# Zero and selector pads of the stacked q/k buffers for batches 1 and 2: filled by SBUF-to-SBUF DMA from slot 0 instead of by GpSimd, with new semaphores and waits

A Trainium2 kernel in raw Bass, reviewed for correctness before it was run.

## The reference

~~~python
import numpy as np
import jax
import jax.numpy as jnp
def _softmax(x, axis=-1):
    return jax.nn.softmax(x, axis=axis)
def _gelu(x):
    return jax.nn.gelu(x, approximate=True)
def _silu(x):
    return jax.nn.silu(x)
def _sigmoid(x):
    return jax.nn.sigmoid(x)
def _layernorm(x, axis=-1, eps=1e-05):
    m = jnp.mean(x, axis=axis, keepdims=True)
    v = jnp.var(x, axis=axis, keepdims=True)
    return (x - m) / jnp.sqrt(v + eps)
def _scatter_add(tgt, idx, src, axis=0):
    return tgt.at[idx].add(src)
def _segment_sum(src, seg, n):
    return jax.ops.segment_sum(src, seg, n)
kernel_name = 'mk_flamingo_gated_d1_seqx_r8_03339c'
def setup_inputs(seed: int=0):
    np.random.seed(seed)
    _w = jnp.asarray
    def _rec_inputs():
        import jax
        import jax.numpy as jnp
        _rk = jax.random.key(seed)
        x = -0.0003929 + 0.9999 * jax.random.normal(jax.random.fold_in(_rk, 1), (4, 256, 128), jnp.float32)
        _lenS = 256 - jax.random.randint(jax.random.fold_in(_rk, 7), (4,), 0, max(1, 256 // 4) + 1, jnp.int32)
        _lenS2 = 512 - jax.random.randint(jax.random.fold_in(_rk, 8), (4,), 0, max(1, 512 // 4) + 1, jnp.int32)
        _ctx_768P = jax.random.normal(jax.random.fold_in(_rk, 11), (4, 16, 96), jnp.float32)
        _ctx_768c = jax.random.dirichlet(jax.random.fold_in(_rk, 511), 0.3 * jnp.ones((16,), jnp.float32), (4, 512))
        _ctx_768t = jnp.einsum('bsk,bkd->bsd', _ctx_768c, _ctx_768P)
        _ctx_768t = _ctx_768t * jax.lax.rsqrt(jnp.mean(jnp.square(_ctx_768t)) + 1e-12) * 0.953939
        ctx_768 = -7.36909e-05 + 0.999899 * (_ctx_768t + 0.3 * jax.random.normal(jax.random.fold_in(_rk, 611), (4, 512, 96), jnp.float32))
        _g = jax.random.normal(jax.random.fold_in(_rk, 9001), (2, 1), jnp.float32)
        _g = jnp.sign(_g) * jnp.maximum(jnp.abs(_g), 1.0) + (_g == 0) * 1.0
        g_xattn = _g[0]
        g_ffn = _g[1]
        return (x, ctx_768, g_xattn, g_ffn)
    x, ctx_768, g_xattn, g_ffn = _rec_inputs()
    def _L0_xattn_setup():
        import jax, jax.numpy as jnp
        import numpy as np
        IMG_DIM, TXT_DIM, HID = (128, 96, 128)
        B, LQ, LK = (8, 256, 256)
        key = jax.random.key(seed)
        ks = jax.random.split(key, 8)
        s_img = 1.0 / np.sqrt(IMG_DIM)
        s_txt = 1.0 / np.sqrt(TXT_DIM)
        return {'image_features': jax.random.normal(ks[0], (B, LQ, IMG_DIM), jnp.float32), 'text_features': jax.random.normal(ks[1], (B, LK, TXT_DIM), jnp.float32), 'Wq': jax.random.uniform(ks[2], (IMG_DIM, HID), jnp.float32, -s_img, s_img), 'bq': jax.random.uniform(ks[3], (HID,), jnp.float32, -s_img, s_img), 'Wk': jax.random.uniform(ks[4], (TXT_DIM, HID), jnp.float32, -s_txt, s_txt), 'bk': jax.random.uniform(ks[5], (HID,), jnp.float32, -s_txt, s_txt), 'Wv': jax.random.uniform(ks[6], (TXT_DIM, HID), jnp.float32, -s_txt, s_txt), 'bv': jax.random.uniform(ks[7], (HID,), jnp.float32, -s_txt, s_txt)}
    _L0_xattn_all = _L0_xattn_setup()
    _L0_xattn_in = {k: v for k, v in _L0_xattn_all.items() if k in ('Wq', 'bq', 'Wk', 'bk', 'Wv', 'bv')}
    del _L0_xattn_all
    def _L0_ffn_setup():
        import jax, jax.numpy as jnp
        import numpy as np
        D_MODEL = 128
        N_HEADS = 16
        D_HEAD = D_MODEL // N_HEADS
        N_EXPERTS = 8
        TOP_K = 2
        D_FF = 256
        EPS = 1e-06
        def rmsnorm(x, w):
            return x * jax.lax.rsqrt(jnp.mean(x * x, axis=-1, keepdims=True) + EPS) * w
        def swiglu(x, w_gate, w_up, w_down):
            return jax.nn.silu(x @ w_gate) * (x @ w_up) @ w_down
        key = jax.random.key(seed)
        ks = jax.random.split(key, 16)
        s = 0.02
        B, S = (2, 256)
        return {'X': jax.random.normal(ks[0], (B, S, D_MODEL), dtype=jnp.float32), 'norm1_w': jnp.ones((D_MODEL,), jnp.float32), 'norm2_w': jnp.ones((D_MODEL,), jnp.float32), 'wq': jax.random.normal(ks[1], (D_MODEL, D_MODEL), jnp.float32) * s, 'wk': jax.random.normal(ks[2], (D_MODEL, D_MODEL), jnp.float32) * s, 'wv': jax.random.normal(ks[3], (D_MODEL, D_MODEL), jnp.float32) * s, 'wo': jax.random.normal(ks[4], (D_MODEL, D_MODEL), jnp.float32) * s, 'router_w': jax.random.normal(ks[5], (D_MODEL, N_EXPERTS), jnp.float32) * s, 'sh_gate': jax.random.normal(ks[6], (D_MODEL, D_FF), jnp.float32) * s, 'sh_up': jax.random.normal(ks[7], (D_MODEL, D_FF), jnp.float32) * s, 'sh_down': jax.random.normal(ks[8], (D_FF, D_MODEL), jnp.float32) * s, 'e_gate': jax.random.normal(ks[9], (N_EXPERTS, D_MODEL, D_FF), jnp.float32) * s, 'e_up': jax.random.normal(ks[10], (N_EXPERTS, D_MODEL, D_FF), jnp.float32) * s, 'e_down': jax.random.normal(ks[11], (N_EXPERTS, D_FF, D_MODEL), jnp.float32) * s}
    _L0_ffn_all = _L0_ffn_setup()
    _L0_ffn_in = {k: v for k, v in _L0_ffn_all.items() if k in ('norm1_w', 'norm2_w', 'wq', 'wk', 'wv', 'wo', 'router_w', 'sh_gate', 'sh_up', 'sh_down', 'e_gate', 'e_up', 'e_down')}
    del _L0_ffn_all
    return {'x': x, 'ctx_768': ctx_768, 'g_xattn': g_xattn, 'g_ffn': g_ffn, 'L0_xattn_Wq': _L0_xattn_in['Wq'], 'L0_xattn_bq': _L0_xattn_in['bq'], 'L0_xattn_Wk': _L0_xattn_in['Wk'], 'L0_xattn_bk': _L0_xattn_in['bk'], 'L0_xattn_Wv': _L0_xattn_in['Wv'], 'L0_xattn_bv': _L0_xattn_in['bv'], 'L0_ffn_norm1_w': _L0_ffn_in['norm1_w'], 'L0_ffn_norm2_w': _L0_ffn_in['norm2_w'], 'L0_ffn_wq': _L0_ffn_in['wq'], 'L0_ffn_wk': _L0_ffn_in['wk'], 'L0_ffn_wv': _L0_ffn_in['wv'], 'L0_ffn_wo': _L0_ffn_in['wo'], 'L0_ffn_router_w': _L0_ffn_in['router_w'], 'L0_ffn_sh_gate': _L0_ffn_in['sh_gate'], 'L0_ffn_sh_up': _L0_ffn_in['sh_up'], 'L0_ffn_sh_down': _L0_ffn_in['sh_down'], 'L0_ffn_e_gate': _L0_ffn_in['e_gate'], 'L0_ffn_e_up': _L0_ffn_in['e_up'], 'L0_ffn_e_down': _L0_ffn_in['e_down']}
def reference(x, ctx_768, g_xattn, g_ffn, L0_xattn_Wq, L0_xattn_bq, L0_xattn_Wk, L0_xattn_bk, L0_xattn_Wv, L0_xattn_bv, L0_ffn_norm1_w, L0_ffn_norm2_w, L0_ffn_wq, L0_ffn_wk, L0_ffn_wv, L0_ffn_wo, L0_ffn_router_w, L0_ffn_sh_gate, L0_ffn_sh_up, L0_ffn_sh_down, L0_ffn_e_gate, L0_ffn_e_up, L0_ffn_e_down):
    import jax
    import jax.numpy as jnp
    def _L0_xattn_ref(image_features, text_features, Wq, bq, Wk, bk, Wv, bv):
        import jax, jax.numpy as jnp
        import numpy as np
        IMG_DIM, TXT_DIM, HID = (128, 96, 128)
        B, LQ, LK = (8, 256, 256)
        query = jnp.einsum('bqi,ih->bqh', image_features, Wq) + bq
        key = jnp.einsum('bkt,th->bkh', text_features, Wk) + bk
        value = jnp.einsum('bkt,th->bkh', text_features, Wv) + bv
        scale = 1.0 / jnp.sqrt(jnp.asarray(HID, query.dtype))
        scores = jnp.einsum('bqh,bkh->bqk', query, key) * scale
        weights = jax.nn.softmax(scores, axis=-1)
        attended = jnp.einsum('bqk,bkh->bqh', weights, value)
        return attended
    def _L0_ffn_ref(X, norm1_w, norm2_w, wq, wk, wv, wo, router_w, sh_gate, sh_up, sh_down, e_gate, e_up, e_down):
        import jax, jax.numpy as jnp
        import numpy as np
        D_MODEL = 128
        N_HEADS = 16
        D_HEAD = D_MODEL // N_HEADS
        N_EXPERTS = 8
        TOP_K = 2
        D_FF = 256
        EPS = 1e-06
        def rmsnorm(x, w):
            return x * jax.lax.rsqrt(jnp.mean(x * x, axis=-1, keepdims=True) + EPS) * w
        def swiglu(x, w_gate, w_up, w_down):
            return jax.nn.silu(x @ w_gate) * (x @ w_up) @ w_down
        B, S, d = X.shape
        scale = 1.0 / jnp.sqrt(jnp.asarray(D_HEAD, X.dtype))
        h = rmsnorm(X, norm1_w)
        q = (h @ wq).reshape(B, S, N_HEADS, D_HEAD)
        k = (h @ wk).reshape(B, S, N_HEADS, D_HEAD)
        v = (h @ wv).reshape(B, S, N_HEADS, D_HEAD)
        scores = jnp.einsum('bshd,bthd->bhst', q, k) * scale
        attn = jax.nn.softmax(scores, axis=-1)
        ctx = jnp.einsum('bhst,bthd->bshd', attn, v).reshape(B, S, d)
        X = X + ctx @ wo
        h2 = rmsnorm(X, norm2_w).reshape(B * S, d)
        logits = h2 @ router_w
        probs = jax.nn.softmax(logits, axis=-1)
        topw, topi = jax.lax.top_k(probs, TOP_K)
        topw = jax.nn.softmax(topw, axis=-1)
        combine = jnp.sum(jax.nn.one_hot(topi, N_EXPERTS, dtype=h2.dtype) * topw[..., None], axis=1)
        shared = swiglu(h2, sh_gate, sh_up, sh_down)
        gate = jnp.einsum('td,edf->etf', h2, e_gate)
        up = jnp.einsum('td,edf->etf', h2, e_up)
        eout = jnp.einsum('etf,efd->etd', jax.nn.silu(gate) * up, e_down)
        spec = jnp.einsum('etd,te->td', eout, combine)
        moe_out = (shared + spec).reshape(B, S, d)
        return X + moe_out
    x = x + jnp.tanh(g_xattn[0]) * _L0_xattn_ref(_layernorm(x, axis=-1), ctx_768, L0_xattn_Wq, L0_xattn_bq, L0_xattn_Wk, L0_xattn_bk, L0_xattn_Wv, L0_xattn_bv)
    x = x + jnp.tanh(g_ffn[0]) * _L0_ffn_ref(_layernorm(x, axis=-1), L0_ffn_norm1_w, L0_ffn_norm2_w, L0_ffn_wq, L0_ffn_wk, L0_ffn_wv, L0_ffn_wo, L0_ffn_router_w, L0_ffn_sh_gate, L0_ffn_sh_up, L0_ffn_sh_down, L0_ffn_e_gate, L0_ffn_e_up, L0_ffn_e_down)
    return x
_drawn_inputs = setup_inputs
def setup_inputs(seed=0):
    import zlib
    import numpy as np
    out = dict(_drawn_inputs(seed))
    spreads = {'L0_ffn_norm1_w': (1.0, 0.6), 'L0_ffn_norm2_w': (1.0, 0.556)}
    factors = {'L0_xattn_bq': 8.0, 'L0_xattn_bk': 8.0, 'L0_ffn_wq': 8.0, 'L0_ffn_wk': 8.0}
    for name, (base, spread) in spreads.items():
        noise = np.random.default_rng([zlib.crc32(name.encode()), seed]).standard_normal(out[name].shape)
        drawn = base * np.exp(spread * noise) if base else spread * noise
        out[name] = jnp.asarray(drawn.astype(out[name].dtype))
    for name, factor in factors.items():
        out[name] = (out[name] * factor).astype(out[name].dtype)
    return out
~~~

## The kernel before

This version passed the check below.

Parts that the change does not touch are left out, as marked.

~~~python
from contextlib import ExitStack
import concourse.bass as bass
from concourse import mybir
ALU = mybir.AluOpType
ACT = mybir.ActivationFunctionType
AX_X = mybir.AxisListType.X
F32 = mybir.dt.float32
F32R = mybir.dt.float32r
I32 = mybir.dt.int32
P = 128
LN_EPS = 1e-5
RMS_EPS = 1e-6
LAG = 12
PV_LAG = LAG + 2
NSTACK = 3
M_STEPS = [("mT0", 8, 8), ("mT1", 16, 16)]
C_STEPS = [("uT0", 30, 30), ("uT1", 31, 31), ("cT", 33, 33), ("wo", 35, 35), ("square", 36, 36), ("h2", 37, 37),
           ("h2T", 40, 40), ("router", 42, 42)]
ROUTE_STEPS = [("route_exp1", 42, 42), ("route_top", 44, 44), ("route_exp2", 44, 44), ("route_weights", 45, 45)]
FIRST_STEPS = """f0 g0 xn0 f1 z0 q0 g1 s0 xn1 s1 p0 f2 q1 o0 p1 s2 g2 o1 s3 n0 p2 xn2 h0 o2 k0 p3 t0
                 q2 o3 s4 n1 w0 f3 s5 h1""".split()
MIXED_STEPS = {0: "p4", 1: "k1 g3", 2: "z1 o4", 3: "p5 xn3", 4: "o5", 5: "q3 n2", 6: "s6", 7: "h2 s7", 8: "p6 w1", 9: "k2 o6 z2 m0", 10: "p7",
               11: "o7", 12: "n3 m1", 14: "h3", 15: "m2 m3", 17: "k3", 18: "m4", 27: "c3", 31: "w2", 42: "m5 m6 m7 m8", 47: "w3"}
BANKS = {"turn": (0, 1, 6), "proj": (2, 3, 7), "sum": (4, 5), "misc": (4, 5)}
EARLY_AT = {47: 1, 62: 1}
EARLY_FROM, EARLY_EVERY = 64, 2
WARM = 11
NEP = 6
NRAW = 2
def bank_uses(kinds, uses):
    place, taken, count = {}, {}, {}
    for n, (kind, use) in enumerate(uses):
        bank = min(kinds[kind], key=lambda i: taken.get(i, i - 8))
        place[use] = (bank, count.get(bank, 0))
        taken[bank], count[bank] = n, count.get(bank, 0) + 1
    return place
def flamingo_block(nc, x_tiles, ctx_T, attn_w, ffn_w, expert_w, out, NB, L):
    D = x_tiles.shape[2]
    KROWS, _, LK = ctx_T.shape
    KD = attn_w.shape[1] - 3 * D - 3
    DC = KD - 1
    NEXP, _, EW = expert_w.shape
    NE = NEXP - 1
    FF = EW // 3
    NT = NB * L // P
    TB = L // P
    KC = LK // P
    DH = 8
    NH = D // DH
    NQ = NH // 4
    SCALE_X = float(D) ** -0.5
    SCALE_H = float(DH) ** -0.5
    NHEADS = NB * NH
    NG = NH // 2
    NSEL = 96
# ... lines 56 to 59 left out
    for b in range(NB):
        steps = M_STEPS + C_STEPS + (ROUTE_STEPS if b % 2 else [])
        for step, fill, read in steps:
            fill_at.setdefault(16 * b + fill, []).append((step, b))
            read_at.setdefault(16 * b + read, []).append((step, b))
    SLOTS_A = max(read_at) + 1
    dense = [(0, 0), (0, 1)] + [(e, b) for b in range(2) for e in range(1, NEXP)]
    dense += [(e, b) for b in range(2, NB) for e in range(NEXP)]
    ND = len(dense)
# ... lines 69 to 72 left out
    def item(n):
        return [("up", n)] + ([("down", n - 1)] if n else [])
    for i in range(SLOTS_A):
        order.append(("a", i))
        order += [step_of(text) for text in MIXED_STEPS.get(i, "").split()]
        if i in EARLY_AT or i >= EARLY_FROM and (i - EARLY_FROM) % EARLY_EVERY == 0:
            order += item(begun)
            if i <= last_exp:
# ... lines 81 to 86 left out
    for stage, i in order:
# ... lines 88 to 103 left out
        if stage == "a":
            if i < NHEADS:
                uses.append(("turn", ("max", i)))
            if 0 <= i - LAG < NHEADS:
                uses.append(("proj", ("exp", i - LAG)))
            if 0 <= i - PV_LAG < NHEADS and (i - PV_LAG) % 4 == 3:
                uses.append(("sum", ("pv", (i - PV_LAG) // 4)))
            for step, b in fill_at.get(i, []):
# ... lines 112 to 121 left out
    with ExitStack() as ctx:
        def sb(name, shape, dt=F32):
            return ctx.enter_context(nc.sbuf_tensor(name, shape, dt))
        def sem(name):
            return ctx.enter_context(nc.semaphore(name))
        banks = [ctx.enter_context(nc.psum_tensor(f"bank{i}", [P, 512], F32)) for i in range(8)]
        filled = [sem(f"filled{i}") for i in range(8)]
        emptied = [sem(f"emptied{i}") for i in range(8)]
        ident = sb("ident", [P, P])
        tg = sb("tg", [P, 2])
        attn_s = sb("attn_s", [P, 3 * D + KD + 3])
# ... lines 133 to 158 left out
        neg_half = sb("neg_half", [P, 2, TB])
        ms2 = sb("ms2", [P, NT])
        split = sb("split", [P, 2, 2, 2, L], F32R)
        vh = sb("vh", [P, 2 * TB, NH, 32])
        q_st = sb("q_st", [P, NSTACK, NG, L], F32R)
        k_st = sb("k_st", [P, NSTACK, NH, L], F32R)
        h2hl = split[:].rearrange("p n h q s -> p (n h q s)").rearrange("p (h s) -> p h s", h=2)
        h2hi, h2lo = h2hl[:, 0], h2hl[:, 1]
        mxs = sb("mxs", [P, 2, TB, NSEL])
        ep = sb("ep", [P, NEP, TB, L])
        u = early[:, 2 * NB * LK:2 * NB * LK + NQ * L].rearrange("p (g s) -> p g s", g=NQ)
        rden = sb("rden", [P, TB, NH])
        cn = sb("cn", [P, TB, NH, DH])
        cT = sb("cT", [D, L])
        h2 = sb("h2", [P, TB, D])
        h2T = early[:, 2 * NB * LK + NQ * L:2 * NB * LK + NQ * L + 2 * L].rearrange("p (n s) -> p n s", n=2)
        rt = sb("rt", [P, 12, NT, NE])
        rs = sb("rs", [P, 12, NT])
        widx = sb("widx", [P, NE])
        cw = sb("cw", [P, NT, NE])
        raw = sb("raw", [P, NRAW, 2, FF])
        down_s = sb("down_s", [P, 2, NEXP * D])
        whi, wlo = sb("whi", [D, NEXP * 2 * FF], F32R), sb("wlo", [D, NEXP * 2 * FF], F32R)
        warm = whi[:, (NEXP - 1) * 2 * FF:]
        ld_x = [sem(f"ld_x{i}") for i in range(2)]
        ld_ctx = [sem(f"ld_ctx{i}") for i in range(2)]
        ld_attn, ld_ffn = sem("ld_attn"), sem("ld_ffn")
        ld_raw, ld_down = [sem(f"ld_raw{e}") for e in range(NRAW)], [sem(f"ld_down{e}") for e in range(NEXP)]
        out_stored = sem("out_stored")
        pool_step, dve_step = sem("pool_step"), sem("dve_step")
        ident_ready, tg_ready, xb_ready = sem("ident_ready"), sem("tg_ready"), sem("xb_ready")
        router_ready, vh_ready, mxs_ready = sem("router_ready"), sem("vh_ready"), sem("mxs_ready")
        pads_ready, picks_ready = sem("pads_ready"), sem("picks_ready")
        stacked = [sem(f"stacked{b}") for b in range(NB)]
        xn_ready, hs_ready, hi_ready = sem("xn_ready"), sem("hs_ready"), sem("hi_ready")
        nb_ready = sem("nb_ready")
        norm1_in, norm1_out, norm2_in, norm2_out, norm3_out = (
            sem("norm1_in"), sem("norm1_out"), sem("norm2_in"), sem("norm2_out"), sem("norm3_out"))
        ms2_ready, h2_ready, h2s_ready, w_split = sem("ms2_ready"), sem("h2_ready"), sem("h2s_ready"), sem("w_split")
        tanh_ready, warm_ready, bqk_ready = sem("tanh_ready"), sem("warm_ready"), sem("bqk_ready")
        route_in, route_exp = sem("route_in"), sem("route_exp")
        def b_of(use):
            return banks[place[use][0]]
        def may_fill(eng, use):
            bank, before = place[use]
            if before:
                eng.wait_ge(emptied[bank], before)
        def full(use):
            return filled[place[use][0]]
        def is_full(eng, use):
            bank, before = place[use]
            eng.wait_ge(filled[bank], before + 1)
        def free(use):
            return emptied[place[use][0]]
        def is_read(eng, use):
            bank, before = place[use]
            eng.wait_ge(emptied[bank], before + 1)
        def k_slot(h):
            return (h % 2) * NG + h // 2
        block = ctx.enter_context(nc.Block())
        def load_expert(sp, e):
            if e >= NRAW:
                sp.wait_ge(w_split, e - NRAW + 1)
            sp.dma_start(raw[:, e % NRAW].rearrange("p k f -> p (k f)"),
                         expert_w[e, :, 0:2 * FF]).then_inc(ld_raw[e % NRAW], 16)
            sp.dma_start(down_s[:, :, e * D:(e + 1) * D],
                         expert_w[e, :, 2 * FF:3 * FF].rearrange("p (f d) -> p f d", f=2)).then_inc(ld_down[e], 16)
        def stack(eng, b, heads):
            s = b % NSTACK
            eng.wait_ge(hi_ready, b + 1)
            is_read(eng, ("qk2", b))
            if b >= NSTACK:
                is_full(eng, ("exp", NH * (b - NSTACK + 1) - 1))
            for p in heads:
                for a in range(2):
                    for c in range(2):
                        r = 32 * p + 16 * a + 8 * c
                        for qk, part, stack in ((0, a, q_st[r:r + 8, s]), (1, c, k_st[r:r + 8, s, p * NG:(p + 1) * NG])):
                            rows = split[64 * p:64 * p + 64, b % 2, part, qk, :].bitcast(F32)
                            eng.dma_start(stack.bitcast(F32), rows).then_inc(stacked[b], 16)
        @block.sync
        def _(sp):
            sp.dma_start(attn_s[:], attn_w).then_inc(ld_attn, 16)
            sp.dma_start(xs[:, 0:4], x_tiles[:, 0:4]).then_inc(ld_x[0], 16)
            sp.dma_start(ctxT[:, 0:1], ctx_T[:, 0:1]).then_inc(ld_ctx[0], 16)
            sp.dma_start(xs[:, 4:8], x_tiles[:, 4:8]).then_inc(ld_x[1], 16)
            sp.dma_start(ctxT[:, 1:4], ctx_T[:, 1:4]).then_inc(ld_ctx[1], 16)
            sp.dma_start(ffn_s[:], ffn_w).then_inc(ld_ffn, 16)
            for e in range(NRAW):
                load_expert(sp, e)
            stack(sp, 0, (0,))
            for b in range(1, NSTACK):
                stack(sp, b, (0, 1))
            for e in range(NRAW, 5):
                load_expert(sp, e)
            stack(sp, NSTACK, (0, 1))
            for e in range(5, NEXP):
                load_expert(sp, e)
            for b in range(NB):
                is_read(sp, ("down", max(n for n, it in enumerate(dense) if it[1] == b)))
                sp.dma_start(out[:, TB * b:TB * (b + 1)], x1[:, TB * b:TB * (b + 1)]).then_inc(out_stored, 16)
            sp.wait_ge(out_stored, 16 * NB)
        @block.gpsimd
        def _(pool):
            done = [0]
            def step(ins):
                done[0] += 1
                ins.then_inc(pool_step, 1)
                pool.wait_ge(pool_step, done[0])
            step(nc.gpsimd.memset(ident[:], 0.0))
            nc.gpsimd.affine_select(out=ident[:], in_=ident[:], compare_op=ALU.not_equal, fill=1.0, base=0,
                                    pattern=[[-1, P]], channel_multiplier=1).then_inc(ident_ready, 1)
            step(nc.gpsimd.memset(neg_half[:], -0.5))
            nc.gpsimd.memset(router_pad[:], 0.0).then_inc(pool_step, 1)
            for i in range(NE):
                last = nc.gpsimd.memset(widx[:, i:i + 1], float(NE - i))
            last.then_inc(pool_step, 1)
            done[0] += 2
            pool.wait_ge(ident_ready, 1)
            pool.wait_ge(pool_step, done[0])
            def norm1(b):
                ts = slice(b * TB, (b + 1) * TB)
                pool.wait_ge(norm1_in, b + 1)
                nc.gpsimd.tensor_tensor(small[:, 8, ts], small[:, 0, ts], neg_half[:, 0], ALU.pow).then_inc(norm1_out, 1)
            def norm2(b):
                ts = slice(b * TB, (b + 1) * TB)
                pool.wait_ge(norm2_in, b + 1)
                nc.gpsimd.tensor_tensor(small[:, 5:7, ts], small[:, 3:5, ts], neg_half[:], ALU.pow).then_inc(norm2_out, 1)
            def norm3(b):
                ts = slice(b * TB, (b + 1) * TB)
                pool.wait_ge(ms2_ready, TB * (b + 1))
                step(nc.gpsimd.tensor_scalar(small[:, 7, ts], ms2[:, ts], RMS_EPS, None, ALU.add))
                nc.gpsimd.tensor_tensor(small[:, 11, ts], small[:, 7, ts], neg_half[:, 0], ALU.pow).then_inc(norm3_out, 1)
            def clear_pads(s):
                words = k_st[:, s].bitcast(F32)
                step(nc.gpsimd.memset(words[0:32, NG:], 0.0))
                step(nc.gpsimd.memset(words[32:64, :NG], 0.0))
                picks = ident[64:NSEL, 64:64 + NH].rearrange("r (g p) -> r p g", p=2)
                for p in range(2):
                    if s > 0:
                        step(nc.gpsimd.tensor_copy(k_st[64:NSEL, s, p * NG:(p + 1) * NG, :],
                                                   picks[:, p].unsqueeze(2).broadcast_to([32, NG, L])))
                nc.gpsimd.memset(q_st[64:NSEL, s].bitcast(F32), 0.0).then_inc(pads_ready, 1)
                pool.wait_ge(pads_ready, s + 1)
            def clear_maxima(b):
                is_full(pool, ("exp", NH * (b - NSTACK + 1) - 1))
                pool.wait_ge(w_split, 5)
                nc.gpsimd.memset(q_st[64:NSEL, b % NSTACK].bitcast(F32), 0.0).then_inc(pads_ready, 1)
                pool.wait_ge(pads_ready, b + 1)
            def add_bias(b):
                pool.wait_ge(ld_x[b // 2], 16)
                pool.wait_ge(xn_ready, b + 1)
                xb = xs[:, b * TB:(b + 1) * TB, :]
                nc.gpsimd.tensor_tensor(xb, xb, bv_row.unsqueeze(1).broadcast_to([P, TB, D]),
                                        ALU.add).then_inc(xb_ready, 1)
            def split_weights(e):
                pool.wait_ge(ld_raw[e % NRAW], 16 * (e // NRAW + 1))
                if e == NEXP - 1:
                    is_full(pool, ("fold", 0))
                ws = slice(e * 2 * FF, (e + 1) * 2 * FF)
                words = raw[:, e % NRAW].rearrange("p k f -> p (k f)")
                step(nc.gpsimd.tensor_copy(whi[:, ws], words))
                nc.gpsimd.tensor_tensor(wlo[:, ws], words, whi[:, ws].bitcast(F32), ALU.subtract).then_inc(w_split, 1)
            def split_h2(b):
                is_read(pool, ("h2T", b))
                if b == 0:
                    pool.wait_ge(stacked[2], 256)
                    pool.wait_ge(stacked[3], 256)
                hs = slice(b * L, (b + 1) * L)
                step(nc.gpsimd.tensor_copy(h2hi[:, hs], h2T[:, b % 2, :]))
                nc.gpsimd.tensor_tensor(h2lo[:, hs], h2T[:, b % 2, :], h2hi[:, hs].bitcast(F32),
                                        ALU.subtract).then_inc(h2s_ready, 1)
            def tables():
                nc.gpsimd.memset(mxs[:], 0.0).then_inc(mxs_ready, 1)
                step(nc.gpsimd.memset(vh[:], 0.0))
                nc.gpsimd.memset(vh[:, :, :, DH:DH + 1], 1.0).then_inc(vh_ready, 1)
                pool.wait_ge(ld_ffn, 16)
                nc.gpsimd.tensor_copy(router_pad[:, 0:NE], router_s).then_inc(router_ready, 1)
            for stage, i in order:
                if stage == "f":
                    norm1(i)
                elif stage == "g":
                    if i == 0:
                        pool.wait_ge(ld_attn, 16)
                        pool.wait_ge(tg_ready, 1)
                        step(nc.gpsimd.tensor_scalar(bv_row, bv_row, tg[:, 0:1], None, ALU.mult))
                    add_bias(i)
                elif stage == "o" and i % TB == TB - 1:
                    norm2(i // TB)
                elif stage == "z":
                    if i > 0:
                        pool.wait_ge(norm1_out, 3)
                        pool.wait_ge(xb_ready, 3)
                        pool.wait_ge(norm2_out, 1)
                        pool.wait_ge(router_ready, 1)
                    clear_pads(i)
                elif stage == "t":
                    tables()
                elif stage == "m":
                    split_weights(i)
                elif stage == "c":
                    clear_maxima(i)
                elif stage == "a":
                    for kind, b in read_at.get(i, []):
                        if kind == "square":
                            norm3(b)
                        if kind == "h2T":
                            split_h2(b)
        @block.scalar
        def _(act):
            act.wait_ge(ld_attn, 16)
            nc.scalar.activation(tg[:], gates, ACT.Tanh).then_inc(tg_ready, 1)
            is_full(act, ("fold", 0))
            nc.scalar.copy(bqk_s[:], b_of(("fold", 0))[0:KD, P:P + 1]).then_inc(bqk_ready, 1)
            nc.scalar.copy(Wqk_s[:], b_of(("fold", 0))[:, 0:KD]).then_inc(free(("fold", 0)), 1)
            def copy_picks(s):
                picks = ident[64:NSEL, 64:64 + NH].rearrange("r (g p) -> r p g", p=2)
                for p in range(2):
                    nc.scalar.copy(k_st[64:NSEL, s, p * NG:(p + 1) * NG, :],
                                   picks[:, p].unsqueeze(2).broadcast_to([32, NG, L])).then_inc(picks_ready, 1)
            act.wait_ge(ident_ready, 1)
            copy_picks(0)
            def v_out(b):
                is_full(act, ("v", b))
                nc.scalar.copy(vx[:, b * KC:(b + 1) * KC, :].rearrange("p c d -> p (c d)"),
                               b_of(("v", b))[:]).then_inc(free(("v", b)), 1)
            def x_exp(i):
                act.wait_ge(nb_ready, i + 1)
                if i >= 2:
                    is_full(act, ("pT", i - 2))
                nc.scalar.activation(probs[:, i % 2, :], b_of(("s", i))[:], ACT.Exp, bias=small[:, 1, i:i + 1],
                                     scale=SCALE_X, accum_out=small[:, 2, i:i + 1]).then_inc(free(("s", i)), 1)
            def x_turned(i):
                is_full(act, ("pT", i))
                if i >= 2:
                    is_full(act, ("o", i - 2))
                nc.scalar.copy(probsT[:, i % 2].rearrange("p c t -> p (c t)"),
                               b_of(("pT", i))[:]).then_inc(free(("pT", i)), 1)
            def h_turned(b):
                is_full(act, ("hT", b))
                if b == 0:
                    act.wait_ge(ld_ffn, 16)
                nc.scalar.activation(xnT[:, b, :], b_of(("hT", b))[:, 0:L], ACT.Copy, scale=n1_s).then_inc(free(("hT", b)), 1)
            def qk_split(b):
                is_full(act, ("qk2", b))
                if b >= 2:
                    act.wait_ge(stacked[b - 2], 256)
                nc.scalar.copy(split[:, b % 2, 0].rearrange("p q s -> p (q s)"),
                               b_of(("qk2", b))[:]).then_inc(hi_ready, 1)
            def v_split(b):
                is_full(act, ("v2", b))
                if b == 0:
                    act.wait_ge(vh_ready, 1)
                if b >= 2:
                    is_full(act, ("pv", NQ * (b - 1) - 1))
                nc.scalar.copy(vh[:, b % 2 * TB:(b % 2 + 1) * TB, :, 0:DH],
                               b_of(("v2", b))[:, 0:TB * D].rearrange("p (t h d) -> p t h d", t=TB, h=NH)
                               ).then_inc(free(("v2", b)), 1)
            def misc(step, b):
                if step in ("mT0", "mT1"):
                    half = int(step[2])
                    use = ("mT", b, half)
                    is_full(act, use)
                    rows = b_of(use)[64:NSEL, 0:L].unsqueeze(1).broadcast_to([32, NG // 2, L])
                    nc.scalar.mul(q_st[64:NSEL, b % NSTACK, 4 * half:4 * half + 4, :], rows, -1.0).then_inc(free(use), 1)
                if step == "cT":
                    is_full(act, ("cT", b))
                    nc.scalar.copy(cT[:], b_of(("cT", b))[:, 0:L]).then_inc(free(("cT", b)), 1)
                if step == "square":
                    is_read(act, ("wo", b))
                    if b >= 1:
                        is_full(act, ("h2T", b - 1))
                    for j in range(TB):
                        i = b * TB + j
                        last = nc.scalar.activation(h2[:, j, :], y[:, i, :], ACT.Square, scale=float(D) ** -0.5,
                                                    accum_out=ms2[:, i:i + 1])
                        last.then_inc(ms2_ready, 1)
                if step == "h2T":
                    is_full(act, ("h2T", b))
                    if b >= 2:
                        act.wait_ge(h2s_ready, b - 1)
                    nc.scalar.activation(h2T[:, b % 2, :], b_of(("h2T", b))[:, 0:L], ACT.Copy,
                                         scale=n2_s).then_inc(free(("h2T", b)), 1)
                g = b // 2
                ts = slice(4 * g, 4 * g + 4)
                if step == "route_exp1":
                    act.wait_ge(route_in, 2 * g + 1)
                    nc.scalar.activation(rt[:, 3, ts, :], rt[:, 2, ts, :], ACT.Exp).then_inc(route_exp, 1)
                if step == "route_exp2":
                    act.wait_ge(route_in, 2 * g + 2)
                    nc.scalar.activation(rs[:, 7, ts], rs[:, 6, ts], ACT.Exp).then_inc(route_exp, 1)
            def a_slot(slot):
                n = slot - LAG
                if 0 <= n < NHEADS:
                    is_full(act, ("exp", n))
                    if n >= NEP:
                        is_full(act, ("pv", (n - NEP) // 4))
                    nc.scalar.activation(ep[:, n % NEP].rearrange("p t s -> p (t s)"), b_of(("exp", n))[:],
                                         ACT.Exp, scale=SCALE_H).then_inc(free(("exp", n)), 1)
                n = slot - PV_LAG - 1
                if 0 <= n < NHEADS and n % 4 == 3:
                    g = n // 4
                    is_full(act, ("pv", g))
# ... lines 462 to 467 left out
            def dense_up(n):
# ... lines 469 to 471 left out
                if n in tanh_items:
                    nc.scalar.activation(silu[:, n % 2], b_of(("gate", n))[:], ACT.Tanh, scale=0.5).then_inc(tanh_ready, 1)
                else:
                    nc.scalar.activation(silu[:, n % 2], b_of(("gate", n))[:],
                                         ACT.Silu).then_inc(free(("gate", n)), 1)
# ... lines 477 to 496 left out
        def _(dve):
# ... lines 498 to 518 left out
            def first_norm(b):
                dve.wait_ge(norm1_out, b + 1)
                for i in range(b * TB, (b + 1) * TB):
                    last = nc.vector.tensor_scalar(y[:, i, :], xs[:, i, :], mv[:, 0, i, 0:1], small[:, 8, i:i + 1],
# ... lines 523 to 540 left out
            def second_norm(b):
                dve.wait_ge(norm2_out, b + 1)
                for i in range(b * TB, (b + 1) * TB):
                    last = nc.vector.tensor_scalar(y[:, i, :], x1[:, i, :], mv[:, 1, i, 0:1], small[:, 5, i:i + 1],
# ... lines 545 to 556 left out
            def x_out(i):
# ... lines 558 to 561 left out
                step(nc.vector.tensor_scalar(small[:, 10, i:i + 1], small[:, 9, i:i + 1], tg[:, 0:1], None, ALU.mult))
                dve.wait_ge(xb_ready, i // TB + 1)
                is_full(dve, ("o", i))
                nc.vector.scalar_tensor_tensor(out=x1[:, i, :], in0=b_of(("o", i))[:, 0:D],
# ... lines 566 to 577 left out
            def routing(kind, g):
# ... lines 579 to 581 left out
                def spread(col):
                    return rs[:, col, ts].unsqueeze(2).broadcast_to(wide)
                lg, d1, ex, pr, eq, key, oh1, p2, oh2 = (rt[:, c, ts, :] for c in (1, 2, 3, 4, 5, 6, 7, 8, 9))
                order = widx[:].unsqueeze(1).broadcast_to(wide)
                if kind == "router":
                    is_read(dve, ("router", groups[g][-1]))
# ... lines 588 to 615 left out
            def misc(kind, b):
                ts = slice(b * TB, (b + 1) * TB)
                if kind in ("uT0", "uT1"):
# ... lines 619 to 621 left out
                    step(nc.vector.reciprocal(rden[:, j, :], heads[:, :, DH]))
                    if b >= 1 and j == 0:
                        is_full(dve, ("cT", b - 1))
                    nc.vector.tensor_tensor(cn[:, j], heads[:, :, 0:DH],
                                            rden[:, j, :].unsqueeze(2).broadcast_to([P, NH, DH]),
                                            ALU.mult).then_inc(free(("uT", b, j)), 1)
                if kind == "wo":
# ... lines 629 to 633 left out
                    step(nc.vector.scalar_tensor_tensor(out=xb, in0=yb, scalar=tg[:, 1:2], in1=xb,
                                                        op0=ALU.mult, op1=ALU.add))
                if kind == "h2":
                    dve.wait_ge(norm3_out, b + 1)
                    for j in range(TB):
                        i = b * TB + j
                        last = nc.vector.tensor_scalar(h2[:, j, :], y[:, i, :], small[:, 11, i:i + 1], None, ALU.mult)
                    last.then_inc(h2_ready, 1)
                if kind == "router":
# ... lines 643 to 649 left out
            def a_slot(slot):
                n = slot
                if n < NHEADS:
                    half, h = n // 8, n % NH
                    if n == 0:
                        dve.wait_ge(mxs_ready, 1)
                    if n % 8 == 0 and half >= 2:
                        is_full(dve, ("mT", (half - 2) // 2, half % 2))
                    is_full(dve, ("max", n))
                    nc.vector.tensor_reduce(mxs[:, half % 2, :, 64 + h:65 + h],
                                            b_of(("max", n))[:].rearrange("p (t s) -> p t s", t=TB),
                                            AX_X, ALU.max).then_inc(free(("max", n)), 1)
                for kind, b in read_at.get(slot, []):
                    misc(kind, b)
            def dense_up(n):
# ... lines 665 to 673 left out
                if n in tanh_items:
                    nc.vector.scalar_tensor_tensor(out=out_t, in0=gated, scalar=0.5, in1=b_of(up)[:],
                                                   op0=ALU.mult, op1=ALU.mult).then_inc(free(up), 1)
                else:
                    nc.vector.tensor_tensor(out_t, gated, b_of(up)[:], ALU.mult).then_inc(free(up), 1)
            def dense_down(n):
                e, b = dense[n]
                is_full(dve, ("down", n))
                for j in range(TB):
                    i = TB * b + j
                    c = tg[:, 1:2] if e == 0 else cw[:, i, e - 1:e]
                    last = nc.vector.scalar_tensor_tensor(out=x1[:, i, :], in0=b_of(("down", n))[:, j * D:(j + 1) * D],
                                                          scalar=c, in1=x1[:, i, :], op0=ALU.mult, op1=ALU.add)
# ... lines 687 to 713 left out
        def _(pe):
            def written(use):
                is_read(pe, use)
            def xn_turn(b):
                pe.wait_ge(xn_ready, b + 1)
                may_fill(pe, ("xnT", b))
                for j in range(TB):
                    last = pe.transpose(b_of(("xnT", b))[:, j * P:(j + 1) * P], y[:, b * TB + j, :], ident[:])
                last.then_inc(full(("xnT", b)), 1)
            def q_proj(b):
# ... lines 724 to 742 left out
            def x_turn(i):
                written(("s", i))
                may_fill(pe, ("pT", i))
                for c in range(KC):
                    last = pe.transpose(b_of(("pT", i))[:, c * P:(c + 1) * P], probs[:, i % 2, c * P:(c + 1) * P], ident[:])
                last.then_inc(full(("pT", i)), 1)
            def x_out(i):
# ... lines 750 to 756 left out
            def h_turn(b):
                pe.wait_ge(hs_ready, b + 1)
                may_fill(pe, ("hT", b))
                for j in range(TB):
                    last = pe.transpose(b_of(("hT", b))[:, j * P:(j + 1) * P], xs[:, b * TB + j, :], ident[:])
                last.then_inc(full(("hT", b)), 1)
            def qk_proj(b):
# ... lines 764 to 778 left out
            def misc(step, b):
                if step in ("mT0", "mT1"):
                    half = int(step[2])
                    use = ("mT", b, half)
                    is_read(pe, ("max", NH * b + 8 * half + 7))
                    may_fill(pe, use)
                    for j in range(TB):
                        last = pe.transpose(b_of(use)[0:NSEL, j * P:(j + 1) * P], mxs[:, half, j, :], ident[:])
                    last.then_inc(full(use), 1)
                if step in ("uT0", "uT1"):
# ... lines 789 to 791 left out
                    for g in range(NQ):
                        last = pe.transpose(b_of(("uT", b, j))[:, g * P:(g + 1) * P], u[:, g, j * P:(j + 1) * P],
                                            ident[:])
                    last.then_inc(full(("uT", b, j)), 1)
                if step == "cT":
# ... lines 797 to 799 left out
                    for j in range(TB):
                        last = pe.transpose(b_of(("cT", b))[:, j * P:(j + 1) * P], cn[:, j].rearrange("p h d -> p (h d)"),
                                            ident[:])
                    last.then_inc(full(("cT", b)), 1)
                if step == "wo":
                    written(("cT", b))
                    may_fill(pe, ("wo", b))
                    for j in range(TB):
                        last = pe.matmul(b_of(("wo", b))[:, j * D:(j + 1) * D], cT[:, j * P:(j + 1) * P], wo_s,
                                         start=True, stop=True)
                    last.then_inc(full(("wo", b)), 1)
                if step == "h2T":
                    pe.wait_ge(h2_ready, b + 1)
                    may_fill(pe, ("h2T", b))
                    for j in range(TB):
                        last = pe.transpose(b_of(("h2T", b))[:, j * P:(j + 1) * P], h2[:, j, :], ident[:])
                    last.then_inc(full(("h2T", b)), 1)
                if step == "router":
                    is_read(pe, ("h2T", b))
                    if b == 0:
                        pe.wait_ge(router_ready, 1)
                    may_fill(pe, ("router", b))
                    for j in range(TB):
                        last = pe.matmul(b_of(("router", b))[:, j * P:(j + 1) * P], h2T[:, b % 2, j * P:(j + 1) * P],
                                         router_pad[:], start=True, stop=True)
                    last.then_inc(full(("router", b)), 1)
            def a_slot(slot):
                n = slot
                if n < NHEADS:
                    b, h = n // NH, n % NH
                    if n == 0:
                        pe.wait_ge(picks_ready, 2)
                    if h == 0:
                        pe.wait_ge(pads_ready, b + 1)
                        pe.wait_ge(stacked[b], 256)
                    may_fill(pe, ("max", n))
                    for j in range(TB):
                        last = pe.matmul(b_of(("max", n))[:, j * L:(j + 1) * L],
                                         q_st[0:NSEL, b % NSTACK, h // 2, j * P:(j + 1) * P],
                                         k_st[0:NSEL, b % NSTACK, k_slot(h), :], start=True, stop=True)
                    last.then_inc(full(("max", n)), 1)
                n = slot - LAG
                if 0 <= n < NHEADS:
                    b, h = n // NH, n % NH
                    if h % 8 == 0:
                        written(("mT", b, h // 8))
                    may_fill(pe, ("exp", n))
                    for j in range(TB):
                        last = pe.matmul(b_of(("exp", n))[:, j * L:(j + 1) * L],
                                         k_st[0:NSEL, b % NSTACK, k_slot(h), j * P:(j + 1) * P],
                                         q_st[0:NSEL, b % NSTACK, h // 2, :], start=True, stop=True)
                    last.then_inc(full(("exp", n)), 1)
                n = slot - PV_LAG
                if 0 <= n < NHEADS and n % 4 == 3:
                    b, g = n // NH, n // 4
                    is_read(pe, ("exp", n - 1))
                    is_read(pe, ("exp", n))
                    written(("v2", b))
                    may_fill(pe, ("pv", g))
                    for j in range(TB):
                        for m in range(4 * g, 4 * g + 4):
                            r = 32 * (m % 4)
                            last = pe.matmul(b_of(("pv", g))[r:r + 32, 0:L], vh[:, b % 2 * TB + j, m % NH, :],
                                             ep[:, m % NEP, j, :], start=(j == 0), stop=(j == TB - 1),
                                             tile_position=(0, r))
                    last.then_inc(full(("pv", g)), 1)
                for step, b in fill_at.get(slot, []):
# ... lines 867 to 923 left out
def kernel(**inputs):
# ... lines 925 to 930 left out
    NB, L, D = x.shape
    NE = get["ffn_router_w"].shape[1]
    f32 = x.dtype
    def rows(a):
        return np.broadcast_to(a.reshape(1, -1), (D, a.size))
    def whole(a):
        return np.concatenate([a, np.zeros((D - a.shape[0], a.shape[1]), f32)])
# ... lines 938 to 958 left out
    args = [nc.dram_tensor(k, a.shape, _mybir.dt.from_np(a.dtype), kind="ExternalInput").ap() for k, a in arrays.items()]
    out = nc.dram_tensor("out_0_dram", arrays["x_tiles"].shape, _mybir.dt.from_np(f32), kind="ExternalOutput").ap()
# ... lines 961 to 964 left out
~~~

## The change

Only slot 0 of `q_st` and `k_st` still gets its zero blocks from GpSimd and its selector rows from ScalarE. A new `copy_pads` on the sync queue then copies those constant regions into slots 1 and 2, which takes two long `clear_pads` calls off GpSimd. Each copied slot has its own semaphore `padded[s]`. TensorE waits on it before the slot's first score matmul, and ScalarE waits on both before it overwrites slot 0's zero rows with maxima. The `pads_ready` counts are renumbered for the two increments that remain.

~~~diff
--- before.py
+++ after.py
@@ -18,9 +18,9 @@
            ("h2T", 40, 40), ("router", 42, 42)]
 ROUTE_STEPS = [("route_exp1", 42, 42), ("route_top", 44, 44), ("route_exp2", 44, 44), ("route_weights", 45, 45)]
 FIRST_STEPS = """f0 g0 xn0 f1 z0 q0 g1 s0 xn1 s1 p0 f2 q1 o0 p1 s2 g2 o1 s3 n0 p2 xn2 h0 o2 k0 p3 t0
                  q2 o3 s4 n1 w0 f3 s5 h1""".split()
-MIXED_STEPS = {0: "p4", 1: "k1 g3", 2: "z1 o4", 3: "p5 xn3", 4: "o5", 5: "q3 n2", 6: "s6", 7: "h2 s7", 8: "p6 w1", 9: "k2 o6 z2 m0", 10: "p7",
+MIXED_STEPS = {0: "p4", 1: "k1 g3", 2: "o4", 3: "p5 xn3", 4: "o5", 5: "q3 n2", 6: "s6", 7: "h2 s7", 8: "p6 w1", 9: "k2 o6 m0", 10: "p7",
                11: "o7", 12: "n3 m1", 14: "h3", 15: "m2 m3", 17: "k3", 18: "m4", 27: "c3", 31: "w2", 42: "m5 m6 m7 m8", 47: "w3"}
 BANKS = {"turn": (0, 1, 6), "proj": (2, 3, 7), "sum": (4, 5), "misc": (4, 5)}
 EARLY_AT = {47: 1, 62: 1}
 EARLY_FROM, EARLY_EVERY = 64, 2
@@ -188,8 +188,9 @@
         pool_step, dve_step = sem("pool_step"), sem("dve_step")
         ident_ready, tg_ready, xb_ready = sem("ident_ready"), sem("tg_ready"), sem("xb_ready")
         router_ready, vh_ready, mxs_ready = sem("router_ready"), sem("vh_ready"), sem("mxs_ready")
         pads_ready, picks_ready = sem("pads_ready"), sem("picks_ready")
+        padded = [sem(f"padded{s}") for s in range(NSTACK)]
         stacked = [sem(f"stacked{b}") for b in range(NB)]
         xn_ready, hs_ready, hi_ready = sem("xn_ready"), sem("hs_ready"), sem("hi_ready")
         nb_ready = sem("nb_ready")
         norm1_in, norm1_out, norm2_in, norm2_out, norm3_out = (
@@ -235,8 +236,14 @@
                         r = 32 * p + 16 * a + 8 * c
                         for qk, part, stack in ((0, a, q_st[r:r + 8, s]), (1, c, k_st[r:r + 8, s, p * NG:(p + 1) * NG])):
                             rows = split[64 * p:64 * p + 64, b % 2, part, qk, :].bitcast(F32)
                             eng.dma_start(stack.bitcast(F32), rows).then_inc(stacked[b], 16)
+        def copy_pads(sp, s):
+            words, maxima = k_st[:].bitcast(F32), q_st[:].bitcast(F32)
+            sp.dma_start(words[0:32, s, NG:], words[0:32, 0, NG:]).then_inc(padded[s], 16)
+            sp.dma_start(words[32:64, s, :NG], words[32:64, 0, :NG]).then_inc(padded[s], 16)
+            sp.dma_start(words[64:NSEL, s], words[64:NSEL, 0]).then_inc(padded[s], 16)
+            sp.dma_start(maxima[64:NSEL, s], maxima[64:NSEL, 0]).then_inc(padded[s], 16)
         @block.sync
         def _(sp):
             sp.dma_start(attn_s[:], attn_w).then_inc(ld_attn, 16)
             sp.dma_start(xs[:, 0:4], x_tiles[:, 0:4]).then_inc(ld_x[0], 16)
@@ -246,8 +253,12 @@
             sp.dma_start(ffn_s[:], ffn_w).then_inc(ld_ffn, 16)
             for e in range(NRAW):
                 load_expert(sp, e)
             stack(sp, 0, (0,))
+            sp.wait_ge(picks_ready, 2)
+            sp.wait_ge(pads_ready, 1)
+            for b in range(1, NSTACK):
+                copy_pads(sp, b)
             for b in range(1, NSTACK):
                 stack(sp, b, (0, 1))
             for e in range(NRAW, 5):
                 load_expert(sp, e)
@@ -292,20 +303,15 @@
             def clear_pads(s):
                 words = k_st[:, s].bitcast(F32)
                 step(nc.gpsimd.memset(words[0:32, NG:], 0.0))
                 step(nc.gpsimd.memset(words[32:64, :NG], 0.0))
-                picks = ident[64:NSEL, 64:64 + NH].rearrange("r (g p) -> r p g", p=2)
-                for p in range(2):
-                    if s > 0:
-                        step(nc.gpsimd.tensor_copy(k_st[64:NSEL, s, p * NG:(p + 1) * NG, :],
-                                                   picks[:, p].unsqueeze(2).broadcast_to([32, NG, L])))
                 nc.gpsimd.memset(q_st[64:NSEL, s].bitcast(F32), 0.0).then_inc(pads_ready, 1)
                 pool.wait_ge(pads_ready, s + 1)
             def clear_maxima(b):
                 is_full(pool, ("exp", NH * (b - NSTACK + 1) - 1))
                 pool.wait_ge(w_split, 5)
                 nc.gpsimd.memset(q_st[64:NSEL, b % NSTACK].bitcast(F32), 0.0).then_inc(pads_ready, 1)
-                pool.wait_ge(pads_ready, b + 1)
+                pool.wait_ge(pads_ready, b - NSTACK + 2)
             def add_bias(b):
                 pool.wait_ge(ld_x[b // 2], 16)
                 pool.wait_ge(xn_ready, b + 1)
                 xb = xs[:, b * TB:(b + 1) * TB, :]
@@ -345,13 +351,10 @@
                     add_bias(i)
                 elif stage == "o" and i % TB == TB - 1:
                     norm2(i // TB)
                 elif stage == "z":
-                    if i > 0:
-                        pool.wait_ge(norm1_out, 3)
-                        pool.wait_ge(xb_ready, 3)
-                        pool.wait_ge(norm2_out, 1)
-                        pool.wait_ge(router_ready, 1)
+                    pool.wait_ge(norm1_out, 2)
+                    pool.wait_ge(xb_ready, 1)
                     clear_pads(i)
                 elif stage == "t":
                     tables()
                 elif stage == "m":
@@ -418,8 +421,11 @@
                 if step in ("mT0", "mT1"):
                     half = int(step[2])
                     use = ("mT", b, half)
                     is_full(act, use)
+                    if b == 0 and half == 0:
+                        for i in range(1, NSTACK):
+                            act.wait_ge(padded[i], 64)
                     rows = b_of(use)[64:NSEL, 0:L].unsqueeze(1).broadcast_to([32, NG // 2, L])
                     nc.scalar.mul(q_st[64:NSEL, b % NSTACK, 4 * half:4 * half + 4, :], rows, -1.0).then_inc(free(use), 1)
                 if step == "cT":
                     is_full(act, ("cT", b))
@@ -829,9 +835,12 @@
                     b, h = n // NH, n % NH
                     if n == 0:
                         pe.wait_ge(picks_ready, 2)
                     if h == 0:
-                        pe.wait_ge(pads_ready, b + 1)
+                        if 1 <= b < NSTACK:
+                            pe.wait_ge(padded[b], 64)
+                        else:
+                            pe.wait_ge(pads_ready, b // NSTACK + 1)
                         pe.wait_ge(stacked[b], 256)
                     may_fill(pe, ("max", n))
                     for j in range(TB):
                         last = pe.matmul(b_of(("max", n))[:, j * L:(j + 1) * L],
~~~

## The check

The check is the build for the chip, then a run in the instruction-level simulator with its race detector on. The run must end, and the outputs must be finite and agree with the reference within bounds. The ways it can end:

A. it passes
B. a data race: two accesses to the same memory (SBUF, PSUM or DRAM) that nothing orders, a PSUM bank conflict among them
C. a semaphore race: a wait that different increments can meet, or an increment or clear that is not ordered with a wait and can change what the wait sees
D. deadlock or hang: instructions wait on each other for ever, whether the build finds the cycle, the simulator stops, or the run times out
E. NaN or inf turns up in an output or on the way
F. wrong values: finite, but they differ from the reference by more than the check allows
G. a read of memory that was never written or still holds another tile's data, or an access out of bounds
H. the build refuses the kernel: no space, an operand or instruction that the hardware rules do not allow, or a check of the builder such as low-precision accumulation
I. the chip stops the program with an error

## The review, before the run

The sizes are NB=4, NSTACK=3, NH=16, NG=8 and NSEL=96.

**Sources of the copies.** `copy_pads` reads four regions of slot 0.
- The two zero blocks of `k_st` are memset under `step(...)`, so each has completed before GpSimd goes on. The `q_st[64:96, 0]` memset itself carries `pads_ready`, so `sp.wait_ge(pads_ready, 1)` covers all three.
- The selector rows `k_st[64:96, 0]` come from the two ScalarE copies in `copy_picks(0)`, one per half of the head slots. `sp.wait_ge(picks_ready, 2)` needs both.
- Every byte read has been written, so no NaN can be copied.

**Destinations against the stack DMAs.** These DMAs run unordered with the pad copies, so they must be disjoint.
- `stack` with p=0 writes k rows 0–31, slots 0–7. With p=1 it writes rows 32–63, slots 8–15.
- The pads are rows 0–31 in slots 8–15, rows 32–63 in slots 0–7, and rows 64–95.
- On `q_st`, stacks write rows 0–63 and the pad is rows 64–95. Nothing overlaps.
- The same argument covers slot 0's sources against the batch 0 and batch 3 stacks.

**Readers of slots 1 and 2.** At h==0, TensorE waits `padded[b]` for 64, which is four DMAs at 16 each. That is the full total, so no partial sum from DMAs in flight can satisfy it. This is the hazard the Trainium skill's DMA page describes for a shared semaphore. The later `exp` matmuls follow in TensorE order.

**Least trusted place: reuse of `q_st[64:96, 0]`.** ScalarE's `mT0` for batch 0 overwrites rows that the DMAs read as zeros.
- The new wait on `padded[1]` and `padded[2]` sits before that `nc.scalar.mul`. `mT1` follows on the same engine.
- The same waits order ScalarE's later maxima writes into slots 1 and 2 after the pad DMA writes.
- `clear_maxima(3)` rewrites slot 0 after `is_full(pool, ("exp", 15))`. The chain is DMA, `padded`, ScalarE `mT`, TensorE `written(("mT", ...))`, `exp` 15, GpSimd. It is ordered.

**Counts of `pads_ready`.** There are two increments: `clear_pads(0)` and `clear_maxima(3)`.
- Batch 0 waits 0//3+1 = 1. Batch 3 waits 3//3+1 = 2.
- GpSimd's own wait in `clear_maxima` is 3-3+2 = 2.
- Only `c3` appears in `MIXED_STEPS`. The second increment is ordered after every wait for 1, SP's included, through the chain above.

**Waits on GpSimd.** `z0` now waits `norm1_out` 2 and `xb_ready` 1. Before it GpSimd has issued f0, g0 and f1, so both values come from its own earlier instructions and the wait is met. The removed waits at z1 and z2 were also on GpSimd's own work. Consumers shown keep direct waits: `first_norm` on `norm1_out`, `x_out` on `xb_ready`, `second_norm` on `norm2_out`, and the router step on `router_ready`. No memory hazard in the visible code leaned on them.

**Deadlock.** ScalarE at slot 8 waits for SP. Before the copies, SP needs `hi_ready` 1, the read of `("qk2", 0)`, the picks and z0. All of these come from stages ahead of slot 8 (k0 is in `FIRST_STEPS`). No cycle.

**Build.** Source and destination are both bitcast to F32, so the HWDGE queue is asked for no cast, which the DMA page reserves for GpSimd. Shapes match: [32, 8, 256], [32, 16, 256] and [32, 8, 256]. Partition is dim 0, and rows are at most 16 KiB contiguous. Three extra semaphores fit, and `padded[0]` is merely unused. No SBUF or PSUM space is added.

**Numerics.** The pads are the same zeros and ones as before, copied bit for bit.

The remaining doubt is an omitted line that still waits on an old `pads_ready` value, or one that relied on GpSimd's removed waits.

Chances: A 88%, B 4%, C 2%, D 3%, E 0.5%, F 1%, G 0.5%, H 1%, I 0%.

Forecast: A

## The result

The version passed the check.

## An earlier try

An earlier version of this change failed with a data race:

~~~text
RaceCondition: Single-core race (core 0)
WRITE(q_st) without proper synchronization with prior op READ(q_st) that updates padded1 to 64, but this WRITE only waited on padded1 >= 0. The prior op is SDMA packets on HWDGE queue of SP (qSPDynamicHW) engines 0,1,2,3,4,5,6,7,8,9,10,11,12,13,14,15 (#21 on engine 0).
Prior Instruction I-77 :  SP DMACopy out=[dt.float32@q_st_set+395264:[[6144, 32], [1, 2048]]] in=[dt.float32@q_st_set+393216:[[6144, 32], [1, 2048]]] queue=qSPDynamicHW mode=Copy oob_is_err=True cce_op=AluOpType.bypass single_packet=False ant_dge_precooked=False  update:S[padded1]+=16
Current Instruction I-389 : ACT Activation wait:S[filled4]>=5 out=[dt.float32r@q_st_set+393216:[[6144, 32], [1, 1024]]] in=[dt.float32@bank4_set+32768:[[512, 32], [0, 4], [1, 256]], 0, -1, 0] func=ActivationFunctionType.Identity  update:S[emptied4]++1
~~~

From that version to this one:

~~~diff
--- before.py
+++ after.py
@@ -252,18 +252,19 @@
             sp.dma_start(ctxT[:, 1:4], ctx_T[:, 1:4]).then_inc(ld_ctx[1], 16)
             sp.dma_start(ffn_s[:], ffn_w).then_inc(ld_ffn, 16)
             for e in range(NRAW):
                 load_expert(sp, e)
             stack(sp, 0, (0,))
             sp.wait_ge(picks_ready, 2)
             sp.wait_ge(pads_ready, 1)
             for b in range(1, NSTACK):
                 copy_pads(sp, b)
+            for b in range(1, NSTACK):
                 stack(sp, b, (0, 1))
             for e in range(NRAW, 5):
                 load_expert(sp, e)
             stack(sp, NSTACK, (0, 1))
             for e in range(5, NEXP):
                 load_expert(sp, e)
             for b in range(NB):
                 is_read(sp, ("down", max(n for n, it in enumerate(dense) if it[1] == b)))
                 sp.dma_start(out[:, TB * b:TB * (b + 1)], x1[:, TB * b:TB * (b + 1)]).then_inc(out_stored, 16)
@@ -415,18 +416,21 @@
                     is_full(act, ("pv", NQ * (b - 1) - 1))
                 nc.scalar.copy(vh[:, b % 2 * TB:(b % 2 + 1) * TB, :, 0:DH],
                                b_of(("v2", b))[:, 0:TB * D].rearrange("p (t h d) -> p t h d", t=TB, h=NH)
                                ).then_inc(free(("v2", b)), 1)
             def misc(step, b):
                 if step in ("mT0", "mT1"):
                     half = int(step[2])
                     use = ("mT", b, half)
                     is_full(act, use)
+                    if b == 0 and half == 0:
+                        for i in range(1, NSTACK):
+                            act.wait_ge(padded[i], 64)
                     rows = b_of(use)[64:NSEL, 0:L].unsqueeze(1).broadcast_to([32, NG // 2, L])
                     nc.scalar.mul(q_st[64:NSEL, b % NSTACK, 4 * half:4 * half + 4, :], rows, -1.0).then_inc(free(use), 1)
                 if step == "cT":
                     is_full(act, ("cT", b))
                     nc.scalar.copy(cT[:], b_of(("cT", b))[:, 0:L]).then_inc(free(("cT", b)), 1)
                 if step == "square":
                     is_read(act, ("wo", b))
                     if b >= 1:
                         is_full(act, ("h2T", b - 1))
~~~

## Which parts matter

Each of these was run through the same check:

- the change without its part at lines 349 to 353 (from `if i > 0:`) of the kernel before: passed the check
- the change without its part at lines 422 to 833 (from `rows = b_of(use)[64:NSEL, 0:L].unsqueeze(1).broadcast_to([32, NG // 2,`) of the kernel before: failed with a data race ("RaceCondition: Single-core race (core 0) / WRITE(q_st) without proper synchronization with prior op READ(q_st) that updates padded2 to 64, but this WRITE only waited on padded2 >= 0. The prior op is SDMA packets on HWDGE queue of SP (qSPDynamicHW) engines 0,1,2,3,4,5,6,7,8,9,10,11,12,13,14,15 (#25 on engine 0). / Prior Instruction I-81 :  SP DMACopy out=[dt.float32@q_st_set+397312:[[6144, 32], [1, 2048]]] in=[dt.float32@q_st_set+393216:[[6144, 32], [1, 2048]]] queue=qSPDynamicHW mode=Copy oob_is_err=True cce_op=AluOpType.bypass single_packet=False ant_dg")

## Why

**Reuse of slot 0's zero rows decides this change.** `copy_pads` reads `maxima[64:NSEL, 0]` twice, once for slot 1 and once for slot 2. ScalarE later writes maxima over those same rows with `nc.scalar.mul(q_st[64:NSEL, b % NSTACK, 4 * half:4 * half + 4, :], rows, -1.0)`. The order comes from `act.wait_ge(padded[i], 64)` for i = 1 and 2, placed just before that write.

The earlier try lacked those waits and failed. Its message can be counted out. A row of `q_st` is 3·8·256 = 6144 elements, so 64·6144 = 393216 is slot 0, row 64, which is the DMA's source. 395264 is 2048 further, which is slot 1. The ScalarE output starts at 393216 with 1024 elements per row: half 0 of slot 0. That is a write over a source that the copy may still be reading, since nothing orders the two, and the message says it "only waited on padded1 >= 0".

The run without lines 422 to 833 fails on the same source. Its destination is 397312, which is slot 2, and it names `padded2`. That part also holds the TensorE wait change, so the run does not isolate the ScalarE wait; the earlier try does that better, although the two loops over `b` were also split since.

**Wait for 64.** Each `padded[s]` gets four DMAs of 16, and nothing else increments it. 64 is therefore reached only when all four have finished. A wait for 48 could be met with one copy unfinished (not run).

**First use of slots 1 and 2.** TensorE waits `pe.wait_ge(padded[b], 64)` for b = 1 and 2. The old line asked for `pads_ready` of `b + 1`, which is 2 at b = 1. The second increment now comes from `clear_maxima(3)`, after exp 15. TensorE issues exp 15 in slot 27, behind its own wait in slot 16, so keeping the old line would hang (not run that far; the race came first).

**`pads_ready` counts.** Two increments remain. GpSimd waits `b - NSTACK + 2` = 2 at b = 3; TensorE waits 1 at b = 0 and 2 at b = 3. The old `b + 1` on GpSimd would ask for 4, which never comes (not run).

**Queue order on SP.** Both copies stand before `stack(sp, 1, ...)`. `stack` for batch 2 waits `hi_ready` 3, which ScalarE gives in k2, listed at slot 9. ScalarE's `mT0` wait is at slot 8. Copies issued behind that stack would leave ScalarE at slot 8 waiting for SP, and SP waiting for ScalarE's later slot 9 (not run).

**Source contents and overlap.** SP waits `picks_ready` 2 and `pads_ready` 1, and the two `k_st` memsets before the last one go through `step`. Pad rows and stacked rows are disjoint: k rows 0–31 hold data in slots 0–7 and pads in 8–15, rows 32–63 the reverse, and rows 64–95 are pads only.

**The z0 waits are not needed.** The run that kept the old block at lines 349 to 353 passed. With only z0 left, that block never waits.

The evidence does not settle whether the split of the two loops on SP was needed for the pass, nor whether the change saves any time.

## On a chip

A simulator pass leaves open whether the chip gives the same result and whether the DMA copies are faster than the GpSimd fills; nothing shown ran on a chip or timed either version. The ordering itself rests on full DMA completion counts, which the Trainium skill's DMA page says mean that all data has landed.

## The review in hindsight

The forecast was right, and the deciding step was the one called least trusted: "ScalarE's `mT0` for batch 0 overwrites rows that the DMAs read as zeros", closed by the wait on `padded[1]` and `padded[2]` ahead of the `nc.scalar.mul`. The earlier try failed at exactly this place without that wait.

The review's treatment of the z0 waits, "both values come from its own earlier instructions and the wait is met", fits the run that passed without them.

The deadlock paragraph was right for the code as written. It says that what SP needs before the copies comes "from stages ahead of slot 8". What it had no need to say is that a copy behind `stack` for batch 2 would be another matter: that stack needs `hi_ready` 3 from slot 9, so the order of the two loops on SP matters.

## What to carry to other kernels

When a constant region is filled by copying it from a first slot, the source becomes a buffer in flight: check that each later compute write of the source, and not only the readers of the destinations, is ordered behind every copy's completion. When some producers of a counted semaphore are removed, recompute every wait on it, including the producer's own. Keep the waits for the source's contents ahead of such copies in the queue, and check that no wait ahead of them needs something that an engine waiting for the copies does only after that wait.
